# A change to a kernel

A Trainium2 kernel in raw Bass. Each change is traced through the code before it is run; then its result is given, and at the end why.

## The inputs

From the reference program:

~~~python
kernel_name = 'mk_seq_preln_d1_jaxref_r8_daf3a8'
~~~

The reference program's inputs, by name, type and shape:

~~~text
L0_attn_x: float32 [1, 2048, 256]
L0_attn_global_tokens: float32 [1, 16, 256]
L0_attn_ln_scale: float32 [256]
L0_attn_ln_bias: float32 [256]
L0_attn_Wq: float32 [256, 256]
L0_attn_Wk: float32 [256, 256]
L0_attn_Wv: float32 [256, 256]
L0_attn_Wo: float32 [256, 256]
L0_ffn_gate_w: float32 [64, 256]
L0_ffn_w_gate: float32 [64, 176, 256]
L0_ffn_w_up: float32 [64, 176, 256]
L0_ffn_w_down: float32 [64, 256, 176]
L0_ffn_sh_gate: float32 [352, 256]
L0_ffn_sh_up: float32 [352, 256]
L0_ffn_sh_down: float32 [256, 352]
~~~

## The kernel

This version passes the check below. Parts that the changes do not touch are left out, as marked.

~~~python
from contextlib import ExitStack
from itertools import groupby
import concourse.bass as bass
from concourse import mybir
F32 = mybir.dt.float32
BF16 = mybir.dt.bfloat16
I32 = mybir.dt.int32
U32 = mybir.dt.uint32
ALU = mybir.AluOpType
ACT = mybir.ActivationFunctionType
AX = mybir.AxisListType
P = 128
T, D = 2048, 256
NT = T // P
DC = D // P
# ... lines 16 to 20 left out
RG = 4
NJ = H // RG
HV = HD + 1
EX, TOPK, F, FS = 64, 6, 176, 352
CAP = 2 * ((T * TOPK + EX - 1) // EX)
MAIN = 256
TPE = CAP // P
FT = F - P
W1C = 2 * P + 64 + FT
META = D
# ... lines 31 to 37 left out
UN = 4
# ... lines 39 to 50 left out
AHEAD = 12
# ... lines 52 to 56 left out
RANKS = [r for first, end in RUNS for r in range(first, end)]
HALF = [BY_RANK[r] for r in RANKS]
KEY = 1 << 18
WSLOT = 2 * W1C + 2 * D
class Step:
    def __init__(self, off, i=None, coef=0):
        self.off, self.i, self.coef = off, i, coef
    def __add__(self, n):
        return Step(self.off + n, self.i, self.coef)
    def __sub__(self, n):
        return self + -n
    def times(self, per, n=0):
        const = per * self.off + n
        return const if self.i is None else self.i * (per * self.coef) + const
    def turn(self, per, n=0, ring=UN):
        const = per * (self.off // ring) + n
        return const if self.i is None else self.i * (per * self.coef // ring) + const
    @property
    def slot(self):
        return self.off % UN
    @property
    def odd(self):
        return self.off % 2
    def first(self, n=1):
        return self.i is None and self.off < n
def build(nc, x, glob, ln_s, ln_b, wq, wk, wv, wo, gate, w1, w2, shg, shu, shd, out):
    rows = nc.dram_tensor("expert_rows", (EX * CAP, ROW), F32, kind="Internal").ap()
    acc_b = nc.dram_tensor("acc_b", (T, D), F32, kind="Internal").ap()
    with ExitStack() as ctx:
        def sb(name, shape, dt=F32):
            return ctx.enter_context(nc.sbuf_tensor(name, shape, dt))
        def sem(name):
            return ctx.enter_context(nc.semaphore(name))
        def sem2(name, n=2):
            return [sem(f"{name}{j}") for j in range(n)]
        PS = ctx.enter_context(nc.psum_tensor("PS", [P, 8, 512], F32))
        passed = sem("passed")
        def hold(e, sm, value):
            e.wait_ge(sm, value)
            if not isinstance(value, int):
                e.sem_inc(passed, 1)
# ... lines 98 to 106 left out
        wq_s, wk_s, wv_s, wo_s = (sb(n, [P, DC, D]) for n in ("wq_s", "wk_s", "wv_s", "wo_s"))
# ... lines 108 to 110 left out
        shd_s = sb("shd_s", [P, 3, D])
        XN = sb("XN", [P, 2, D])
# ... lines 113 to 132 left out
        SMX = sb("SMX", [P, NT * D])
        SM = SMX[:, 0:2 * H * NK].rearrange("p (t h k) -> p t h k", t=2, h=H)
        XA = SMX[:, 0:NTL * D].rearrange("p (t d) -> p t d", t=NTL)
        smax = sb("smax", [P, 2, H])
        PT = sb("PT", [P, RG, NJ, P])
        rden = sb("rden", [P, H])
        AO = sb("AO", [P, 2, D])
        AOT = sb("AOT", [P, 2, DC, P])
        X1 = sb("X1", [P, NT, D])
# ... lines 142 to 153 left out
        half = sb("half", [P, TOPK // 2, EX], BF16)
# ... lines 155 to 160 left out
        slot = sb("slot", [P, UN, TOPK], I32)
# ... lines 162 to 178 left out
        TH = sb("TH", [P, FC, P])
        SG1 = sb("SG1", [P, FC, P])
        SH = sb("SH", [P, FC, P])
        TH2 = sb("TH2", [P, FC, 2 * P])
        SG2 = sb("SG2", [P, FC, 2 * P])
        SH2 = sb("SH2", [P, FC, 2 * P])
        W1 = sb("W1", [P, UN, DC, W1C])
        W2 = sb("W2", [P, UN, 2, D])
        XG = sb("XG", [P, UN, 2, ROW])
        XET = sb("XET", [P, 2, DC, MAIN])
        hit = sb("hit", [P, 2, TOPK])
        wsel = sb("wsel", [P, AHEAD, 2])
# ... lines 191 to 197 stand in the diff
        XB_flat = XB[:, :, :].rearrange("p t d -> p (t d)")
        VW_flat = VW[:, :, :, :, :].rearrange("p u n h v -> p (u n h v)")
        lent = [(XB_flat, k) for k in range(3)] + [(zero[:, :], 0)] + [(SMX[:, :], k) for k in range(3)] + [(VW_flat, 0)]
        def w1_home(j):
            if j < UN:
                return W1[:, j]
            flat, k = lent[j - UN]
            return flat[:, k * WSLOT:k * WSLOT + 2 * W1C].rearrange("p (c n) -> p c n", c=DC)
        def w2_home(j):
            if j < UN:
                return W2[:, j]
            flat, k = lent[j - UN]
            return flat[:, k * WSLOT + 2 * W1C:(k + 1) * WSLOT].rearrange("p (t d) -> p t d", t=2)
        W1S = [w1_home(j) for j in range(AHEAD)]
        W2S = [w2_home(j) for j in range(AHEAD)]
# ... lines 213 to 252 left out
        ew_loaded = sem2("ew_loaded", AHEAD)
        w2_doubled = sem("w2_doubled")
        idx_ready = sem("idx_ready")
        xg_loaded = sem2("xg_loaded", UN)
        dve_e = sem("dve_e")
        et_done, et_evac = sem("et_done"), sem("et_evac")
        gu_done, gt_done = sem("gu_done"), sem("gt_done")
        silu_ready, h_ready = sem("silu_ready"), sem("h_ready")
        dn_done, y_ready = sem("dn_done"), sem("y_ready")
# ... lines 262 to 265 left out
        S_ps = PS[:, 0:4, 0:NJ * NK].rearrange("p g (j k) -> p g j k", j=NJ)
        SM_v = SM[:, :, :, :].rearrange("p t (g j) k -> p t g j k", g=RG)
        PT_ps = PS[0:NK, 0:4, :].rearrange("p g (j q) -> p g j q", j=NJ)
        AOT_ps = PS[:, 4, 0:D].rearrange("p (c q) -> p c q", c=DC)
        XT_ps = PS[:, 4, D:2 * D].rearrange("p (c q) -> p c q", c=DC)
        O_ps = PS[:, 4, 0:H * HV].rearrange("p (h v) -> p h v", h=H)
        X2T_ps = PS[:, 5, 0:D].rearrange("p (c q) -> p c q", c=DC)
        gate_ps = PS[:, 5, D:D + EX]
        pos_ps = PS[:, 5, D + EX:D + 2 * EX]
        cnt_ps = PS[:, 5, D + 2 * EX:D + 3 * EX]
        order_ps = PS[:, 5, 0:EX]
        sorted_ps = PS[0:1, 5, EX:2 * EX]
        down_ps = PS[:, 6, 0:D]
        V_ps = PS[:, 6, 0:D]
        WO_ps = PS[:, 6, D:2 * D]
        last_pos_ps = PS[:, 6, 0:EX]
        u_ps = PS[:, 6, 0:FSP].rearrange("p (f t) -> p f t", f=FC)
        Q_ps = PS[:, 7, 0:D].rearrange("p (c q) -> p c q", c=DC)
        K_ps = PS[:, 7, D:2 * D].rearrange("p (c q) -> p c q", c=DC)
        g_ps = PS[:, 7, 0:FSP].rearrange("p (f t) -> p f t", f=FC)
        LB, LP, LC, LD, LE, LF = 1, 2, 3, 4, 5, 6
        def steps(step):
            for j in range(max(LP + NT + NPAIR + 1, NT + LF)):
                step(j)
# ... lines 290 to 295 left out
        def pair_halves():
            yield 0, slice(0, 2)
            yield 1, slice(2, FC)
        def pair_ps(first, h):
            n = (2 - h) * 2 * P
            return PS[:, first + h, 0:n].rearrange("p (f t) -> p f t", t=2 * P)
# ... lines 302 to 305 left out
        def in_flight(engine, step, even):
            if not even:
                for p in range(EX):
                    step(Step(p))
                return
            for p in range(AHEAD):
                step(Step(p))
            with engine.Fori(0, EX // AHEAD - 2) as i:
                for j in range(AHEAD):
                    step(Step(AHEAD + j, i, AHEAD))
            for p in range(AHEAD * (EX // AHEAD - 1), EX):
                step(Step(p))
        def rest_in_flight(engine, step):
            with engine.Fori(0, EX // AHEAD) as i:
                for j in range(AHEAD):
                    step(Step(EX + j, i, AHEAD))
            for p in range(EX + EX // AHEAD * AHEAD, 2 * EX):
                step(Step(p))
        def has(e, end):
            return e.i is not None or 0 <= e.off < end
# ... lines 326 to 329 left out
        def moved(half):
            return (half + 15) // 16 * 16
        def home(e):
            return e.off % AHEAD
        def y_home(e):
            return e.off % YS
        def y_uses(j, end=EX):
            return (end - 1 - j) // YS + 1
        def adds_before(e, nt):
            return e.turn(32, 0, YS) if nt == 2 else e.turn(16, 16 * y_uses(y_home(e)), YS)
        def sums_before(e, nt):
            return e.times(2) if nt == 2 else e.times(1, EX)
# ... lines 342 to 351 left out
        def _(sp):
# ... lines 353 to 368 left out
            def weights(e, j):
                sp.dma_start(W1S[j], w1[bass.ds(e, 1)].rearrange("e p c n -> p (e c) n")).then_inc(ew_loaded[j], 16)
                sp.dma_start(W2S[j][:, 0, :], w2[bass.ds(e, 1), 0:P].rearrange("e p n -> p (e n)")).then_inc(ew_loaded[j], 16)
                sp.dma_start(W2S[j][0:FT, 1, :], w2[bass.ds(e, 1), P:F].rearrange("e p n -> p (e n)"))\
                  .then_inc(ew_loaded[j], 16)
            slots = rows.rearrange("(e s) r -> e s r", e=EX)
            def expert_rows(e, j, first, nt, half=P):
                h = moved(half)
                sp.dma_start(XG[0:h, j, 0:nt, :],
                             slots[bass.ds(e, 1), first:first + nt * h, :].rearrange("e (p t) r -> p (e t) r", t=nt))\
                  .then_inc(xg_loaded[j], 16)
            def expert(p):
                return sp.value_load(ids[0:1, bass.ds(p, 1)], min_val=0, max_val=EX - 1)
            def step(s):
                a = s
                if live(a):
                    sp.wait_ge(v_evac, a + 1)
                    if a >= UN:
                        sp.wait_ge(pv_done, RG * (a - UN + 1))
                    v = a % UN
                    sp.dma_start(VW[WIN:WK, v, 0], VS[0:BLK, a % UN]).then_inc(vw_loaded[v], 16)
                    sp.dma_start(VW[0:WK, v, 1], VS[BLK - WIN:P, a % UN]).then_inc(vw_loaded[v], 16)
                    if a > 0:
                        sp.dma_start(VW[0:WIN, v, 0], VS[P - WIN:P, (a - 1) % UN]).then_inc(vw_loaded[v], 16)
                if s == LF + 2:
                    for j in range(UN):
                        weights(j, j)
                if s == 2 * LF:
                    for t in range(TPE):
                        sp.wait_ge(tile_zeroed[t], 16 * ZN)
                    sp.wait_ge(b_ready, 16)
            steps(step)
# ... lines 401 to 403 left out
            sp.wait_ge(routed, 1)
            for j in range(UN):
                expert_rows(j, j, 0, 2)
            for j in range(FIXED, AHEAD - 2):
                weights(expert(j), j)
            full = sp.value_load(crowded[0:1, 0:1], min_val=0, max_val=T)
            with sp.If(full < 1):
                for p in range(EX - UN):
                    sp.wait_ge(et_done, p + 1)
                    sp.wait_ge(idx_ready, p + 1)
                    n = p + UN
                    expert_rows(expert(n), n % UN, 0, 2, HALF[n])
                    if p < 2:
                        weights(expert(AHEAD - 2 + p), AHEAD - 2 + p)
                    if p + AHEAD < EX:
                        sp.wait_ge(dn_done, p + 1)
                        weights(expert(p + AHEAD), p % AHEAD)
            with sp.Else():
                for j in range(AHEAD - 2, AHEAD):
                    weights(expert(j), j)
                with sp.Fori(0, EX // AHEAD - 1) as i:
                    for j in range(AHEAD):
                        hold(sp, et_done, i * AHEAD + (j + 1))
                        hold(sp, idx_ready, i * AHEAD + (j + 1))
                        expert_rows(expert(i * AHEAD + (j + UN)), j % UN, 0, 2)
                        hold(sp, dn_done, i * AHEAD + (j + 1))
                        weights(expert(i * AHEAD + (j + AHEAD)), j)
                for p in range(EX - EX % AHEAD - AHEAD, EX - UN):
                    sp.wait_ge(et_done, p + 1)
                    sp.wait_ge(idx_ready, p + 1)
                    expert_rows(expert(p + UN), p % UN, 0, 2)
                    if p + AHEAD < EX:
                        sp.wait_ge(dn_done, p + 1)
                        weights(expert(p + AHEAD), p % AHEAD)
                def rest(p, j):
                    hold(sp, idx_ready, p + (EX - UN + 1))
                    hold(sp, dn_done, p + (EX - UN + 1))
                    e = expert(p)
                    expert_rows(e, j % UN, MAIN, 1)
                    weights(e, j % AHEAD)
                with sp.Fori(0, EX // AHEAD) as i:
                    for j in range(AHEAD):
                        rest(i * AHEAD + j, EX + j)
                for p in range(EX - EX % AHEAD, EX):
                    rest(p, EX + p)
                sp.wait_ge(order_ready, 1)
            sp.wait_ge(adds_closed, 1)
            sp.dma_start(XA[:, :, :], tokens(out, NT - NTL, NTL)).then_inc(rest_loaded, 16)
# ... lines 452 to 458 left out
        def _(pe):
            def warm(n):
                for _ in range(n):
                    pe.matmul(PS[0:WK, 5, 0:P], ident[:, 0:WK], ident[:, :], start=True, stop=True)
            pe.wait_ge(ident_ready, 1)
            warm(WARM[0])
            def global_keys():
                pe.wait_ge(gkv_loaded, 16 * 3)
                for c in range(DC):
                    for d in range(DC):
                        mm = pe.matmul(PS[:, 0, c * G:(c + 1) * G], wk_s[:, d, c * P:(c + 1) * P], gT[:, d, :],
                                       start=(d == 0), stop=(d == DC - 1))
                mm.then_inc(glob_done, 1)
            def global_values():
                for d in range(DC):
                    mm = pe.matmul(PS[WK:NK, 5, 0:D], gT[:, d, :], wv_s[:, d, :], start=(d == 0), stop=(d == DC - 1),
# ... lines 475 to 490 left out
            def step(s):
                a, b1, b2, c, d1, d2, e1, e2 = (s - k for k in (0, LB, LP, LC, LD, LE, LE, LF))
                if live(b1):
# ... lines 494 to 500 left out
                    for half in range(2):
                        for k in range(DC):
                            for w in range(NB):
                                for g in (2 * half, 2 * half + 1):
                                    r = slice(32 * g, 32 * g + 32)
# ... lines 506 to 519 left out
                if live(a):
# ... lines 521 to 535 left out
                    elif a < LP:
# ... lines 537 to 621 left out
                if live(b2):
# ... lines 623 to 628 left out
                    for n in range(RG):
                        pe.wait_ge(pt_evac, RG * b2 + n + 1)
                        for k in range(DC):
                            for e in range(2):
                                h = 8 * k + 2 * n + e
                                for q in range(NB):
                                    mm = pe.matmul(O_ps[q * BLK:(q + 1) * BLK, h, :],
                                                   PT[0:NK, n, NB * k + q, e * BLK:(e + 1) * BLK],
# ... lines 637 to 662 left out
            def pair_down(p):
# ... lines 664 to 669 left out
                for t in range(2):
                    for f in range(FC):
                        mm = pe.matmul(PS[:, ps, t * D:(t + 1) * D], hid[:, f, t * P:(t + 1) * P], shd_s[:, f, :],
                                       start=(f == 0), stop=(f == FC - 1))
                mm.then_inc(d2_done, 1)
            for s in range(NT + 1):
                step(s)
# ... lines 677 to 715 left out
            def values():
                pe.wait_ge(aot_evac, B)
                pe.wait_ge(vw_loaded[B % UN], vw_all(B))
                for n in range(RG):
                    pe.wait_ge(pt_evac, RG * B + n + 1)
                    for k in range(DC):
                        for e in range(2):
                            h = 8 * k + 2 * n + e
                            for q in range(NB):
                                mm = pe.matmul(O_ps[q * BLK:(q + 1) * BLK, h, :],
                                               PT[0:NK, n, NB * k + q, e * BLK:(e + 1) * BLK],
# ... lines 727 to 775 left out
            def experts(nt, end, half):
                def rows_t(e):
                    h = half(e)
                    pe.wait_ge(xg_loaded[e.slot], e.turn(16, 16))
                    if not e.first(2):
                        pe.wait_ge(et_evac, e.times(1, -1))
                    for t in range(nt):
                        for d in range(DC):
                            mm = pe.transpose(PS[:, e.odd, d * MAIN + t * h:d * MAIN + (t + 1) * h],
                                              XG[0:h, e.slot, t, d * P:(d + 1) * P], ident[0:h, 0:h])
                    mm.then_inc(et_done, 1)
                def hidden(e):
                    j, q, n = home(e), e.odd, nt * half(e)
                    pe.wait_ge(ew_loaded[j], e.turn(48, 48, AHEAD))
                    pe.wait_ge(et_evac, e.times(1, 1))
                    if not e.first(2):
                        pe.wait_ge(h_ready, e.times(2, -2))
                    for u in range(2):
                        for d in range(DC):
                            mm = pe.matmul(PS[:, 2 + q, u * MAIN:u * MAIN + n], W1S[j][:, d, u * P:(u + 1) * P],
                                           XET[:, q, d, 0:n], start=(d == 0), stop=(d == DC - 1))
                    mm.then_inc(gu_done, 1)
                    for d in range(DC):
# ... lines 799 to 830 stand in the diff
                rows_t(Step(0))
# ... lines 832 to 838 stand in the diff
                pair_up(NPAIR, pair_halves())
                pair_gate(NPAIR + 1)
                pair_down(NPAIR)
                pair_up(NPAIR + 1, pair_halves())
                pair_down(NPAIR + 1)
            with pe.If(full < 1):
                experts(2, EX, graded_half)
                closing()
            with pe.Else():
                experts(2, EX, even_half)
                experts(1, 2 * EX, even_half)
# ... lines 850 to 852 left out
        def _(act):
# ... lines 854 to 868 left out
            def globals_in():
                act.wait_ge(glob_done, 1)
                gk = PS[:, 0, 0:DC * G].rearrange("p (c g) -> p c g", c=DC)
# ... lines 872 to 881 left out
            def pt_copies(b, first):
                for n in (first, first + 1):
# ... lines 884 to 886 left out
                    act.copy(PT[0:NK, n], PT_ps[:, n]).then_inc(pt_evac, 1)
# ... lines 888 to 900 left out
            def step(s):
                a, b1, b2, c, d1, d2, e1 = (s - k for k in (0, LB, LP, LC, LD, LE, LE))
                if s == LF + 1:
                    na = T // P * D // 4
# ... lines 905 to 970 left out
            for s in range(NT + 1):
                step(s)
# ... lines 973 to 1006 left out
                pair_tanh(p)
            act.wait_ge(order_ready, 1)
            full = act.value_load(crowded[0:1, 0:1], min_val=0, max_val=T)
            def experts(nt, end, half):
                def silus(e):
                    q, n = e.odd, nt * half(e)
                    act.wait_ge(gu_done, e.times(1, 1))
                    if not e.first(2):
                        act.wait_ge(h_ready, e.times(2, -2))
                    act.activation(SL[:, q, 0, 0:n], PS[:, 2 + q, 0:n], ACT.Silu).then_inc(silu_ready, 1)
                    act.wait_ge(gt_done, e.times(1, 1))
                    act.activation(SL[0:FT, q, 1, 0:n], PS[0:FT, TAIL[q], 0:n], ACT.Silu).then_inc(silu_ready, 1)
                def weighted(e):
                    h = half(e)
                    act.wait_ge(dn_done, e.times(1, 1))
                    act.wait_ge(idx_ready, e.times(1, 1))
                    if not e.first(YS):
                        act.wait_ge(y_stored[y_home(e)], adds_before(e, nt))
                    for t in range(nt):
                        act.mul(YE[0:h, y_home(e), t, :], PS[0:h, 5 + t, e.odd * D:(e.odd + 1) * D],
                                wsel[0:h, home(e), t:t + 1]).then_inc(y_ready, 1)
                def doubled(e):
# ... lines 1029 to 1047 stand in the diff
                    for h, fs in pair_halves():
                        act.wait_ge(g2_done, 2 * p + h + 1)
                        if p > NPAIR:
                            act.wait_ge(sh2_ready, 2 * (p - 1) + h + 1)
                        elif p > 0:
                            act.wait_ge(sg2_ready, 2 * (p - 1) + h + 1)
                        act.activation(TH2[:, fs, :], pair_ps(0, h), ACT.Silu).then_inc(th2_ready, 1)
            with act.If(full < 1):
                experts(2, EX, graded_half)
                closing()
            with act.Else():
                experts(2, EX, even_half)
# ... lines 1060 to 1063 left out
        def _(dve):
# ... lines 1065 to 1071 left out
            class Chain:
                def __init__(self, sem, s, per, base=0):
                    self.sem, self.s, self.per, self.n, self.base = sem, s, per, 0, base
                def __call__(self, ins, held=False):
                    self.n += 1
                    ins.then_inc(self.sem, 1)
                    value = self.s.times(self.per, self.base + self.n)
                    if held:
                        hold(dve, self.sem, value)
                    else:
                        dve.wait_ge(self.sem, value)
                def end(self):
# ... lines 1084 to 1095 left out
            def global_values():
                dve.wait_ge(glob_done, 2)
                for t in range(UN):
                    for k in range(NB):
                        i = dve.tensor_copy(VW[WK:NK, t, k, :, 0:HD], PS[WK:NK, 5, 0:D].rearrange("p (h v) -> p h v", h=H))
# ... lines 1101 to 1118 left out
            def residual(c):
# ... lines 1120 to 1123 left out
                signal(dve.scalar_tensor_tensor(out=x1, in0=x1, scalar=res_scale[:, c:c + 1], in1=WO_ps,
                                                op0=ALU.mult, op1=ALU.add), x1_ready, c + 1)
# ... lines 1126 to 1130 left out
            def weights(d2):
                wts = XR[:, d2 % UN, META + TOPK:META + 2 * TOPK]
                dve.wait_ge(gexp_ready, d2 + 1)
                link(dve.scalar_tensor_tensor(out=wsum[:, :], in0=gsum[:, :], scalar=1e-20, in1=esum[:, :],
                                              op0=ALU.mult, op1=ALU.add))
                link(dve.reciprocal(winv[:, :], wsum[:, :]))
                dve.tensor_scalar(wts, etop[:, :], winv[:, 0:1], None, ALU.mult).then_inc(wts_ready, 1)
            def marks(d2, ps=pos_ps):
                dve.wait_ge(pos_done, d2 + 1)
                signal(dve.tensor_tensor(hotp[:, :, :], hot[:, d2 % 2],
                                         ps.unsqueeze(1).broadcast_to([P, TOPK, EX]), ALU.mult), pos_read, d2 + 1)
            def choice(d1):
# ... lines 1143 to 1146 left out
                dve.tensor_scalar(gmax[:, :], top[:, 0:1], -1.0, None, ALU.mult).then_inc(gmax_ready, 1)
                signal(dve.max_index(topi[:, :], top[:, :], gate_ps), topi_ready, d1 + 1)
            def slots(d2):
                link(dve.tensor_reduce(place[:, :], hotp[:, :, :], AX.X, ALU.add))
                link(dve.tensor_scalar(over[:, :], place[:, :], float(CAP - 1), float(BIG), ALU.is_gt, ALU.mult))
                link(dve.scalar_tensor_tensor(out=slotf[:, :], in0=XR[:, d2 % UN, META:META + TOPK], scalar=float(CAP),
                                              in1=place[:, :], op0=ALU.mult, op1=ALU.add))
                if d2 >= UN:
                    dve.wait_ge(slot_stored[d2 % UN], 96 * (d2 // UN))
                signal(dve.tensor_tensor(slot[:, d2 % UN, :], slotf[:, :], over[:, :], ALU.add), slot_ready, d2 + 1)
            def lists(d1):
# ... lines 1158 to 1164 left out
                link(dve.tensor_tensor(half[:, :, :], hot[:, d1 % 2, 0:n, :], hot[:, d1 % 2, n:2 * n, :], ALU.add))
                link(dve.tensor_tensor(half[:, 0, :], half[:, 0, :], half[:, 1, :], ALU.add))
                signal(dve.tensor_tensor(M[:, d1 % 2, :], half[:, 0, :], half[:, 2, :], ALU.add), m_ready, d1 + 1)
            def rows(c):
# ... lines 1169 to 1172 left out
                dve.tensor_scalar(XR[:, c % UN, 0:D], X1[:, c, :], mv3[:, 0:1], rstd3[:, 0:1],
                                  ALU.subtract, ALU.mult).then_inc(x2_ready, 1)
            def attended(b2):
# ... lines 1176 to 1179 left out
                dve.tensor_tensor(AO[:, b2 % 2, :].rearrange("p (h v) -> p h v", h=H), O_ps[:, :, 0:HD],
                                  rden[:, :].unsqueeze(2).broadcast_to([P, H, HD]), ALU.mult).then_inc(ao_ready, 1)
            def step(s):
                b1, b2, c, d1, d2, e1, e2 = (s - k for k in (LB, LP, LC, LD, LE, LE, LF))
                if live(b1):
# ... lines 1185 to 1189 left out
                    for g in range(RG):
# ... lines 1191 to 1197 left out
                        dve.scalar_tensor_tensor(out=sm, in0=sp_, scalar=SM_SCALE,
                                                 in1=mk,
                                                 op0=ALU.mult, op1=ALU.add).then_inc(s_read, 1)
# ... lines 1201 to 1204 left out
                if live(b1):
                    for k in range(2):
# ... lines 1207 to 1209 left out
                        h = slice(8 * k, 8 * k + 8)
                        dve.tensor_reduce(smax[:, b1 % 2, h], SM[:, b1 % 2, h, :], AX.X, ALU.max, negate=True)\
                           .then_inc(max_ready, 1)
                if live(b1) and b1 + 2 in BY_DVE:
# ... lines 1214 to 1216 left out
                    dve.tensor_scalar(XN[:, n % 2, :], X1[:, n, :], scale1[:, n:n + 1], shift1[:, n:n + 1],
                                      ALU.mult, ALU.add).then_inc(xn_by_dve, 1)
# ... lines 1219 to 1226 left out
                if early(e1):
# ... lines 1228 to 1230 left out
                    dve.scalar_tensor_tensor(out=SG1[:, :, :], in0=TH[:, :, :], scalar=1.0, in1=g_ps,
                                             op0=ALU.add, op1=ALU.mult).then_inc(sg_ready, 1)
                if live(c):
                    residual(c)
                if live(d2):
                    weights(d2)
# ... lines 1237 to 1245 left out
                if early(e1):
# ... lines 1247 to 1250 left out
                    dve.scalar_tensor_tensor(out=SH[:, :, :], in0=SG1[:, :, :], scalar=0.5, in1=u_ps,
                                             op0=ALU.mult, op1=ALU.mult).then_inc(sh_mul, 1)
                if live(b2):
                    attended(b2)
            def pair_add(p):
                dve.wait_ge(d2_done, p + 1)
                for t in range(2):
                    b = NL + 2 * p + t
                    dve.scalar_tensor_tensor(out=X1[:, b, :], in0=PS[:, pair_home(p)[1], t * D:(t + 1) * D],
                                             scalar=res_shift[:, b:b + 1], in1=X1[:, b, :],
                                             op0=ALU.add, op1=ALU.add).then_inc(sh_add, 1)
            def pair_product(p):
                for h, fs in pair_halves():
# ... lines 1264 to 1266 left out
                    dve.scalar_tensor_tensor(out=SG2[:, fs, :], in0=TH2[:, fs, :], scalar=1.0, in1=pair_ps(0, h),
                                             op0=ALU.add, op1=ALU.mult).then_inc(sg2_ready, 1)
            def pair_hidden(p):
                for h, fs in pair_halves():
# ... lines 1271 to 1274 left out
                    dve.scalar_tensor_tensor(out=pair_home(p)[0][:, fs, :], in0=SG2[:, fs, :], scalar=0.5, in1=pair_ps(2, h),
                                             op0=ALU.mult, op1=ALU.mult).then_inc(sh2_ready, 1)
            for s in range(NT + 1):
                step(s)
            B = NT - 1
            weights(B - 3)
# ... lines 1281 to 1287 left out
            weights(B - 2)
# ... lines 1289 to 1296 left out
            weights(B - 1)
# ... lines 1298 to 1304 left out
            weights(B)
# ... lines 1306 to 1310 left out
            def ranks():
# ... lines 1312 to 1314 left out
                link(dve.tensor_tensor(diag[:, :], cnt_ps[0:EX, :], eye, ALU.mult))
                link(dve.tensor_reduce(count_e[:, :], diag[:, :], AX.X, ALU.add))
                link(dve.scalar_tensor_tensor(out=key_row[:, :], in0=cnt_ps[0:EX, :], scalar=float(EX), in1=tie[:, :],
                                              op0=ALU.mult, op1=ALU.add))
                link(dve.tensor_tensor(diag[:, :], key_row[:, :], eye, ALU.mult))
# ... lines 1320 to 1342 left out
            def experts(nt, end, half):
                def choices(e):
                    h = moved(half(e))
                    j, k = e.slot, home(e)
                    link = Chain(dve_e, e, NE)
                    dve.wait_ge(xg_loaded[j], e.turn(16, 16))
                    if nt == 1:
                        dve.wait_ge(y_stored[y_home(e)], adds_before(e, nt))
                    elif not e.first(AHEAD):
                        dve.wait_ge(y_stored[y_home(e)], e.turn(32, -32, YS))
                    idx, wts = (XG[0:h, j, 0:nt, META + n * TOPK:META + (n + 1) * TOPK] for n in range(2))
                    token = XG[0:h, j, 0:nt, META + 2 * TOPK]
                    hh = hit[0:h, 0:nt, :]
                    which = e if nt == 2 else e - EX
                    link(dve.scalar_tensor_tensor(out=hh, in0=idx, scalar=by_rank[0:h, bass.ds(which.times(1), 1)], in1=wts,
                                                  op0=ALU.is_equal, op1=ALU.mult))
                    link(dve.tensor_reduce(wsel[0:h, k, 0:nt], hh, AX.X, ALU.add))
                    link(dve.tensor_scalar(lost[0:h, 0:nt], token, 0.0, float(BIG), ALU.is_equal, ALU.mult))
                    dve.scalar_tensor_tensor(out=dest[0:h, k, 0:nt], in0=lost[0:h, 0:nt], scalar=-1.0, in1=token,
                                             op0=ALU.add, op1=ALU.add).then_inc(idx_ready, 1)
                    link.end()
                def rows_t(e):
                    n = nt * half(e)
                    dve.wait_ge(et_done, e.times(1, 1))
                    if not e.first(2):
                        dve.wait_ge(gt_done, e.times(1, -1))
                    dve.tensor_copy(XET[:, e.odd, :, 0:n],
                                    PS[:, e.odd, :].rearrange("p (c n) -> p c n", c=DC)[:, :, 0:n]).then_inc(et_evac, 1)
# ... lines 1371 to 1396 stand in the diff
                if nt == 2:
                    pair_add(NPAIR - 2)
# ... lines 1399 to 1408 stand in the diff
                for h, fs in pair_halves():
                    dve.wait_ge(th2_ready, 2 * p + h + 1)
                    dve.wait_ge(u2_done, 2 * p + h + 1)
                    dve.tensor_tensor(hid[:, fs, :], TH2[:, fs, :], pair_ps(2, h), ALU.mult).then_inc(sh2_ready, 1)
            def closing():
                dve.wait_ge(d2_done, NPAIR)
                tail_product(NPAIR)
                tail_product(NPAIR + 1)
                dve.wait_ge(rest_loaded, 32)
                dve.wait_ge(out_filled, 16 * 3)
                signal(dve.tensor_tensor(X1[:, NT - NTL:NT, :], XA[:, :, :], XB[:, 0:NTL, :], ALU.add), rest_summed, 1)
# ... lines 1420 to 1430 left out
        def _(pool):
# ... lines 1432 to 1443 left out
            def norms(first, n):
                r = slice(first, first + n)
                mean, var, p = mv1[:, r, 0], mv1[:, r, 1], power[:, 0:n]
                pool.wait_ge(var1_ready, first + n)
                link(pool.tensor_scalar(vt1[:, r], var, 1.0 + LN_EPS, LN_EPS * LN_EPS, ALU.mult, ALU.add))
                pool.tensor_scalar(neg1[:, r], mean, -1.0, None, ALU.mult)
                link(pool.tensor_tensor(scale1[:, r], vt1[:, r], p, ALU.pow))
                pool.tensor_tensor(shift1[:, r], neg1[:, r], scale1[:, r], ALU.mult).then_inc(norm_ready, 1)
            def residual_norms(first, n):
                r = slice(first, first + n)
# ... lines 1454 to 1456 left out
                pool.tensor_tensor(res_shift[:, r], neg1[:, r], rt1[:, r], ALU.mult)
# ... lines 1458 to 1482 left out
            def order_constants():
# ... lines 1484 to 1487 left out
                pool.tensor_scalar(tie[:, 0:FIXED], tie[:, 0:FIXED], float(KEY), None, ALU.mult)
# ... lines 1489 to 1494 left out
                for rank_0, end in RUNS:
                    n = end - rank_0
# ... lines 1497 to 1501 left out
            def step(s):
                b1, c, d1, d2 = s - LB, s - LC, s - LD, s - LE
                def root(c):
                    pool.wait_ge(var_ready, c + 1)
                    if c > 0:
                        pool.wait_ge(x2_ready, c)
                    pool.tensor_tensor(rstd3[:, :], veps[:, :], power[:, 0:1], ALU.pow).then_inc(rstd_ready, 1)
                if live(c) and c < NT - 1:
                    root(c)
                if s == LF + 3:
                    order_constants()
                if c * 2 in range(ZN):
                    for k in (2 * c, 2 * c + 1):
                        zero_piece(pool, 2, k).then_inc(tile_zeroed[2], 16)
                if live(d1):
                    if d1 >= UN:
                        pool.wait_ge(slot_stored[d1 % UN], 96 * (d1 // UN))
                    pool.tensor_copy(XR[:, d1 % UN, META + 2 * TOPK:META + 2 * TOPK + 1], token1[:, d1:d1 + 1])\
                        .then_inc(token_ready, 1)
                if live(d2):
                    pool.wait_ge(pos_done, d2 + 1)
                    pool.wait_ge(m_ready, d2 + 1)
                    if d2 > 0:
                        pool.wait_ge(macc_ready, d2)
                    pool.tensor_tensor(Macc[:, :], Macc[:, :], M[:, d2 % 2, :], ALU.add).then_inc(macc_ready, 1)
                    if d2 < TPE:
                        pool.wait_ge(tile_zeroed[d2], 16 * ZN)
                    pool.wait_ge(slot_ready, d2 + 1)
                    pool.wait_ge(wts_ready, d2 + 1)
                    pool.wait_ge(token_ready, d2 + 1)
                    if live(b1 + 1):
                        pool.wait_ge(s_done, 2 * (b1 + 2))
                    elif b1 >= NT:
                        pool.wait_ge(pv_done, RG * NT)
                    for k in range(TOPK):
                        if c == NT - 1 and k == TOPK // 2:
                            root(c)
                        pool.indirect_dma_start(rows, bass.IndirectOffsetOnAxis(ap=slot[:, d2 % UN, k:k + 1], axis=0),
                                                XR[:, d2 % UN, :], None, bounds_check=EX * CAP - 1,
                                                oob_is_err=False).then_inc(slot_stored[d2 % UN], 16)
            steps(step)
# ... lines 1543 to 1553 left out
            def added(e, target, nt, h):
                for t in range(nt):
                    hold(pool, y_ready, sums_before(e, nt) + (t + 1))
                    pool.indirect_dma_start(target, bass.IndirectOffsetOnAxis(ap=dest[0:h, home(e), t:t + 1], axis=0),
                                            YE[0:h, y_home(e), t, :], None, bounds_check=T - 1, oob_is_err=False,
                                            compute_op=ALU.add).then_inc(y_stored[y_home(e)], 16)
            def main(e, h):
                hold(pool, idx_ready, e.times(1, 1))
                if not e.first(2):
                    before = e - 2
                    hold(pool, y_stored[y_home(before)], before.turn(32, 32, YS))
                elif e.odd:
                    pool.wait_ge(out_filled, 16 * 3)
                added(e, out if e.odd else acc_b, 2, h)
# ... lines 1568 to 1571 left out
            def rest(e):
                hold(pool, idx_ready, e.times(1, 1))
                before = e - 1
                hold(pool, y_stored[y_home(before)], before.turn(16, 16 * y_uses(y_home(before)) + 16, YS))
# ... lines 1576 to 1583 left out
            def fold():
                def piece(v):
                    return v[0:(NT - NTL) * P, :].rearrange("(p n) d -> p (n d)", p=P).rearrange("p (k w) -> p k w", w=4 * D)
# ... lines 1587 to 1589 left out
            with pool.Else():
                in_flight(pool, main_even, True)
                landed(2)
                rest_in_flight(pool, rest)
# ... lines 1594 to 1598 left out
def kernel(**inputs):
# ... lines 1600 to 1606 left out
    w1 = _np.zeros((EX, D, W1C), wg.dtype)
    w1[:, :, 0:P] = wg[:, :, 0:P]
    w1[:, :, P:2 * P] = wu[:, :, 0:P]
    w1[:, :, 2 * P:2 * P + FT] = wg[:, :, P:F]
    w1[:, :, 2 * P + 64:W1C] = wu[:, :, P:F]
    data = [
        ("x", a["L0_attn_x"].reshape(T, D)), ("glob", a["L0_attn_global_tokens"].reshape(G, D).T),
# ... lines 1614 to 1626 left out
    args.append(nc.dram_tensor("out", (T, D), F32, kind="ExternalOutput").ap())
    build(nc, *args)
    r = _run(nc, [arrays], core_ids=[0])
    return r.results[0]["out"].reshape(1, T, D)
~~~

## The check

Each version is built for the chip and then run in the instruction-level simulator with its race detector on. The run must end, and the outputs must be finite and agree with the reference within bounds. A version can fail by a data race, a semaphore race, a deadlock, NaN or inf, wrong values, a read of memory that it has not written, or a refusal by the build. The simulator fills memory that was never written with NaN and refuses most reads of bytes that still belong to an earlier tile.

## Change 1, to the kernel above

~~~diff
--- before.py
+++ after.py
@@ -191,7 +191,7 @@
         lost = sb("lost", [P, 2])
         dest = sb("dest", [P, AHEAD, 2], I32)
         SL = sb("SL", [P, 2, 2, MAIN])
-        HE = sb("HE", [P, 2, 2, MAIN])
+        HE = PT[:, :, :, :].rearrange("p g j q -> p (g j q)").rearrange("p (u t n) -> p u t n", u=UN, t=2)
         YE = sb("YE", [P, YS, 2, D])
         zero = sb("zero", [P, ZW])
         XB = sb("XB", [P, NT, D])
@@ -799,32 +799,52 @@
                         mm = pe.matmul(PS[0:W1C - 2 * P, TAIL[q], 0:n], W1S[j][:, d, 2 * P:W1C], XET[:, q, d, 0:n],
                                        start=(d == 0), stop=(d == DC - 1))
                     mm.then_inc(gt_done, 1)
+                def down_head(e, opens):
+                    j, h = home(e), half(e)
+                    c = slice(e.odd * D, (e.odd + 1) * D)
+                    for t in range(nt):
+                        pe.matmul(PS[0:h, 5 + t, c], HE[:, e.slot, 0, t * h:(t + 1) * h], W2S[j][:, 0, :],
+                                  start=opens, stop=False)
+                def down_tail(e, closes):
+                    j, h = home(e), half(e)
+                    c = slice(e.odd * D, (e.odd + 1) * D)
+                    for t in range(nt):
+                        r = slice(64 * t, 64 * t + FT)
+                        mm = pe.matmul(PS[0:h, 5 + t, c], HE[r, e.slot, 1, t * h:(t + 1) * h], W2S[j][r, 1, :],
+                                       start=False, stop=closes)
+                    mm.then_inc(dn_done, 1)
                 def down(e):
-                    j, q, h = home(e), e.odd, half(e)
                     pe.wait_ge(h_ready, e.times(2, 2))
-                    if nt == 2:
-                        pe.wait_ge(w2_doubled, e.times(1, 1))
+                    pe.wait_ge(y_ready, sums_before(e, nt))
+                    down_head(e, True)
+                    down_tail(e, True)
+                def down_two(e):
+                    pe.wait_ge(h_ready, e.times(2, 4))
+                    pe.wait_ge(w2_doubled, e.times(1, 2))
                     if not e.first():
                         pe.wait_ge(y_ready, sums_before(e, nt))
-                    c = slice(q * D, (q + 1) * D)
-                    for t in range(nt):
-                        pe.matmul(PS[0:h, 5 + t, c], HE[:, q, 0, t * h:(t + 1) * h], W2S[j][:, 0, :], start=True, stop=False)
-                    for t in range(nt):
-                        r = slice(64 * t, 64 * t + FT)
-                        mm = pe.matmul(PS[0:h, 5 + t, c], HE[r, q, 1, t * h:(t + 1) * h], W2S[j][r, 1, :],
-                                       start=False, stop=True)
-                    mm.then_inc(dn_done, 1)
-                def step(e):
+                    down_head(e, True)
+                    down_head(e + 1, False)
+                    down_tail(e, False)
+                    down_tail(e + 1, True)
+                def step_one(e):
                     if has(e + 1, end):
                         hidden(e + 1)
                     if has(e + 2, end):
                         rows_t(e + 2)
                     down(e)
+                def step(e):
+                    if has(e + 2, end):
+                        hidden(e + 2)
+                    if has(e + 4, end):
+                        rows_t(e + 4)
+                    if e.odd:
+                        down_two(e - 1)
                 if nt == 1:
                     rows_t(Step(EX))
                     rows_t(Step(EX + 1))
                     hidden(Step(EX))
-                    rest_in_flight(pe, step)
+                    rest_in_flight(pe, step_one)
                     return
                 pair_down(NPAIR - 2)
                 pe.wait_ge(sg2_ready, 2 * NPAIR)
@@ -832,7 +852,10 @@
                 rows_t(Step(1))
                 pair_down(NPAIR - 1)
                 hidden(Step(0))
+                rows_t(Step(2))
                 pe.wait_ge(sh_add, NT - NTL)
+                hidden(Step(1))
+                rows_t(Step(3))
                 in_flight(pe, step, half is even_half)
             def closing():
                 pair_gate(NPAIR)
@@ -1029,19 +1052,25 @@
                     j = home(e)
                     act.wait_ge(ew_loaded[j], e.turn(48, 48, AHEAD))
                     act.copy(W2S[j][64:64 + FT, 1, :], W2S[j][0:FT, 1, :]).then_inc(w2_doubled, 1)
-                def step(e):
+                def step_one(e):
                     if has(e + 1, end):
                         silus(e + 1)
                     weighted(e)
-                    if nt == 2 and has(e + 2, end):
+                def step(e):
+                    if has(e + 2, end):
+                        silus(e + 2)
                         doubled(e + 2)
+                    if e.odd:
+                        weighted(e - 1)
+                        weighted(e)
                 if nt == 1:
                     silus(Step(EX))
-                    rest_in_flight(act, step)
+                    rest_in_flight(act, step_one)
                     return
                 doubled(Step(0))
                 doubled(Step(1))
                 silus(Step(0))
+                silus(Step(1))
                 in_flight(act, step, half is even_half)
             def closing():
                 for p in range(NPAIR, NPAIR + NTP):
@@ -1371,26 +1400,29 @@
                 def product(e):
                     q, n = e.odd, nt * half(e)
                     dve.wait_ge(silu_ready, e.times(2, 1))
-                    if not e.first(2):
-                        dve.wait_ge(dn_done, e.times(1, -1))
-                    dve.tensor_tensor(HE[:, q, 0, 0:n], SL[:, q, 0, 0:n], PS[:, 2 + q, MAIN:MAIN + n], ALU.mult)\
+                    if not e.first(UN):
+                        dve.wait_ge(dn_done, e.times(1, 1 - UN))
+                    dve.tensor_tensor(HE[:, e.slot, 0, 0:n], SL[:, q, 0, 0:n], PS[:, 2 + q, MAIN:MAIN + n], ALU.mult)\
                        .then_inc(h_ready, 1)
                 def tail_products(e):
                     q, h = e.odd, half(e)
                     dve.wait_ge(silu_ready, e.times(2, 2))
                     for t in range(nt):
                         c = slice(t * h, (t + 1) * h)
-                        i = dve.tensor_tensor(HE[64 * t:64 * t + FT, q, 1, c], SL[0:FT, q, 1, c],
+                        i = dve.tensor_tensor(HE[64 * t:64 * t + FT, e.slot, 1, c], SL[0:FT, q, 1, c],
                                               PS[64:64 + FT, TAIL[q], c], ALU.mult)
                     i.then_inc(h_ready, 1)
+                lead = nt
+                def ahead(e):
+                    if has(e, end):
+                        product(e)
+                    if has(e + lead, end):
+                        rows_t(e + lead)
+                    if has(e, end):
+                        tail_products(e)
+                        choices(e)
                 def step(e):
-                    if has(e + 1, end):
-                        product(e + 1)
-                    if has(e + 2, end):
-                        rows_t(e + 2)
-                    if has(e + 1, end):
-                        tail_products(e + 1)
-                        choices(e + 1)
+                    ahead(e + nt)
                 first = Step(0 if nt == 2 else EX)
                 rows_t(first)
                 rows_t(first + 1)
@@ -1399,10 +1431,13 @@
                     pair_add(NPAIR - 1)
                 choices(first)
                 product(first)
-                tail_products(first)
                 if nt == 1:
+                    tail_products(first)
                     rest_in_flight(dve, step)
                 else:
+                    rows_t(first + 2)
+                    tail_products(first)
+                    ahead(first + 1)
                     in_flight(dve, step, half is even_half)
             def tail_product(p):
                 hid = pair_home(p)[0]
~~~

### Trace

1. Hunks in order.
- HE stops being its own SBUF tensor and becomes a view of PT, indexed by slot (UN=4) instead of parity.
- PE: `down` is split into `down_head` and `down_tail`. `down_two` handles an even/odd pair in banks 5 and 6 with one start per bank. `step` now runs `hidden(e + 2)`, `rows_t(e + 4)`, then `down_two(e - 1)` on odd e. `step_one` keeps the old order for nt=1.
- PE prologue: adds `rows_t(Step(2))`, `hidden(Step(1))`, `rows_t(Step(3))`.
- ACT: `silus(e + 2)`, `doubled(e + 2)`, and two `weighted` calls on odd e; the prologue adds `silus(Step(1))`.
- DVE: `product` and `tail_products` write HE by slot, the dn_done wait becomes `e.times(1, 1 - UN)`, and the new `ahead` runs nt ahead. The prologue adds `rows_t(first + 2)` and `ahead(first + 1)`.
- SP and Pool are untouched.

2. HE on PT, size. The index `h = 8 * k + 2 * n + e` gives H=16, so NJ=4. PT holds 4·4·128 = 2048 floats per partition and HE takes 4·2·256 = 2048. The sizes match, and SBUF use shrinks.

3. HE on PT, ordering. Can the first `product(0)` overwrite PT before `values()` reads it? The product waits on silu_ready 1, which ACT raises after gu_done 1, which PE attaches to a matmul issued after `values()`. The Trainium skill's TensorE page says matmuls complete in program order. ACT's PT copies precede those reads through pt_evac. `product` writes all 128 partitions of half 0. The tails write partitions 0..47 and 64..111 of half 1, which are exactly the rows `down_tail` reads. This is closed.

4. HE slot reuse. `product(4)` writes slot 0 and waits dn_done ≥ 4+1-4 = 1, which is down(0). `product(5)` waits for 2. Those counts cover the previous tenant. For nt=1, `product(64)` waits dn_done ≥ 61, covering expert 60 in slot 0.

5. PSUM bits in `down_two`. `down_head(e, True)` clears bank 5 and bank 6 over the quadrants of half(e). `down_head(e + 1, False)` then finds clear bits in the other D columns and overwrites. Both tails accumulate. The PSUM page of the Trainium skill allows this when columns are disjoint and the second group's quadrants lie inside the cleared ones. With even_half that holds if the halves are equal. With graded_half it needs HALF[e+1] to reach no further quadrant than HALF[e], and RUNS and BY_RANK are left out. This point stays unresolved.

6. Evacuation of banks 5 and 6. `down_two(e)` waits y_ready ≥ 2e, so for e=2 it waits for 4, meaning both t of experts 0 and 1. ACT reads only after dn_done reaches its count. dn_done 1 is raised by expert 0's tail while expert 1's tail still follows in the same banks. May ACT's `weighted(0)` read bank 5 while PE runs `down_tail(e + 1)`? ACT waits only `dn_done, e.times(1, 1)` = 1. Nothing else printed in `weighted` waits for dn_done 2: idx_ready 1 says nothing of PE's `down_tail(e + 1)`. This overlap of a ScalarE read with a TensorE write in one bank and quadrant is possible once execution gets there. Whether it gets there is tested next.

7. PE order over the first trips: rows_t(0), rows_t(1), hidden(0), rows_t(2), hidden(1), rows_t(3). Step 0 gives hidden(2), rows_t(4). Step 1 gives hidden(3), rows_t(5), down_two(0). The first dn_done increment therefore comes after rows_t(5).

8. Inputs needed up to there.
- rows_t(2) needs et_evac 1, and xg_loaded[2]=16 from the initial four loads.
- DVE runs rows_t(0), rows_t(1), choices(0), product(0), rows_t(2), tail(0), then product(1), rows_t(3), tail(1), choices(1). Its rows_t(2) needs gt_done 1, which hidden(0) gives. Its rows_t(3) needs et_done 4 and gt_done 2, both issued by PE before step 0.
- hidden(2) needs et_evac 3 and h_ready 2. hidden(3) needs et_evac 4 and h_ready 4. All are reachable.
- rows_t(4) needs xg_loaded[0] ≥ 32.

9. What does SP supply? In the `full < 1` branch at p=0, `sp.wait_ge(et_done, 1)` and `sp.wait_ge(idx_ready, 1)` are met, `expert_rows(expert(4), 0, ...)` goes out, then weights for position 10. Next, `p + AHEAD < EX` is 12 < 64, so `sp.wait_ge(dn_done, 1)`. Only after it does p=1 issue `expert_rows(expert(5), 1, ...)`.

10. PE at rows_t(5): `pe.wait_ge(xg_loaded[e.slot], e.turn(16, 16))` is slot 1, value 16·(5//4)+16 = 32. xg_loaded[1] stands at 16 from the initial load of position 1. The printed incrementer is `expert_rows` on SP, and its next use of slot 1 is the p=1 load behind dn_done ≥ 1. PE raises dn_done first in down_two(0), behind rows_t(5). PE waits for SP and SP waits for PE.

11. Does the old order show why this never arose? It ran rows_t(2), down(0), rows_t(3), down(1), rows_t(4), down(2), rows_t(5), so dn_done stood at 3 when slot 1's second load was needed. Now rows_t(5) stands before the first down.

12. Else branch: at j=0, SP's Fori issues expert_rows(4), then `hold(sp, dn_done, 1)`, then at j=1 the load of position 5. PE's `in_flight` with even_half runs the same steps 0 and 1. The same cycle closes, so the branch taken does not matter.

13. Does the overlap of step 6 come first? It requires dn_done ≥ 1, which is never reached. The uncertain quadrants of step 5 also lie in down_two, which is never issued. HE's new alias is ordered. The forecast is that the run stops with PE on xg_loaded[1] ≥ 32 and SP on dn_done ≥ 1, on every schedule.

Verdict before the run: it deadlocks (chance of passing: 2 in 100).

### Result

The version deadlocked.

~~~text
DeadlockException: Deadlock detected!
simulate(): machine quiescent with 5 timeline(s) still parked — deadlock:
  Core 0: SP waits for PE, PE waits for SP.
  The program has branches, so an instruction said to be still to come may never run.
  Core 0: SP is stuck at I-361 (TensorLoad, kernel.py:381): dn_done (Sem217) is 0 and must be >= 1. PE I-6566 (Matmult, kernel.py:813) would add 1, but comes 11 instructions after I-6554, where PE is stuck; 119 more instructions would add to it.
  Core 0: PE is stuck at I-6554 (EventSemaphore, just before kernel.py:784): xg_loaded1 (Sem207) is 16 and must be >= 32. SP I-399 (DMACopy, kernel.py:377) would add 16, but comes 14 instructions after I-361, where SP is stuck; 24 more instructions would add to it.
  Core 0: ACT is stuck at I-10231 (EventSemaphore, just before kernel.py:1049): dn_done (Sem217) is 0 and must be >= 1. PE I-6566 (Matmult, kernel.py:813) would add 1, but comes 11 instructions after I-6554, where PE is stuck; 119 more instructions would add to it.
  Core 0: DVE is stuck at I-13074 (EventSemaphore, just before kernel.py:1398): et_done (Sem211) is 5 and must be >= 6. PE I-6558 (Matmult, kernel.py:784) would add 1, but comes 4 instructions after I-6554, where PE is stuck; 114 more instructions would add to it.
  Core 0: PL is stuck at I-16320 (RegisterMove, just before kernel.py:1592): y_ready (Sem218) is 0 and must be >= 1. ACT I-10232 (Activation, kernel.py:1049) would add 1, but comes 1 instruction after I-10231, where ACT is stuck; 223 more instructions would add to it.
~~~

## Trying a fix

Step 10 found it: PE's xg_loaded1, 16 against 32, and SP's dn_done, 0 against 1, are its two waits. A repair must put `down_two(e - 1)` before `rows_t(e + 4)`; SP's order can stay. Steps 6 and 5 then become reachable, so evacuation and head order need guarding too.

~~~diff
--- before.py
+++ after.py
@@ -824,6 +824,6 @@
                     if not e.first():
                         pe.wait_ge(y_ready, sums_before(e, nt))
-                    down_head(e, True)
-                    down_head(e + 1, False)
+                    for k, m in enumerate(sorted((e, e + 1), key=half, reverse=True)):
+                        down_head(m, k == 0)
                     down_tail(e, False)
                     down_tail(e + 1, True)
@@ -837,8 +837,8 @@
                     if has(e + 2, end):
                         hidden(e + 2)
+                    if e.odd:
+                        down_two(e - 1)
                     if has(e + 4, end):
                         rows_t(e + 4)
-                    if e.odd:
-                        down_two(e - 1)
                 if nt == 1:
                     rows_t(Step(EX))
@@ -1042,5 +1042,5 @@
                 def weighted(e):
                     h = half(e)
-                    act.wait_ge(dn_done, e.times(1, 1))
+                    act.wait_ge(dn_done, e.times(1, 2 - e.odd if nt == 2 else 1))
                     act.wait_ge(idx_ready, e.times(1, 1))
                     if not e.first(YS):
~~~

`down_two(0)` needs only products 0 and 1, so dn_done reaches 2 before `rows_t(5)`, and each later odd load follows likewise. ACT now reads banks 5 and 6 only after both tails, and the wider head clears every quadrant of its pair. Both tails come from one `down_two`, so the higher count adds no cycle. The remaining risk lies in left-out waits, such as those of `pair_down` in `closing`, and in the value of `YS`. Chance of passing: 80 in 100.

The patched version passed the check.

The pass confirms that the cycle is gone (the patched version was not run on a chip). The order change cures it; PE gives up `rows_t(e + 4)` ahead of `down_two(e - 1)` on odd steps. The forecast's "needs only products 0 and 1" is false: `down_two` also waits `w2_doubled, e.times(1, 2)`. The ACT wait cures step 6's overlap. The sorted heads guard against left-out `RUNS` and `BY_RANK`; no hunk ran alone. The "must" in the try is too strong: SP could instead have issued the rows of p=1 before its wait for dn_done 1, since those rows need only et_done 2 and idx_ready 2.

## Why change 1 failed

What decides it is in the code: the wait at the head of each queue stands before the increment that the other queue needs. In the old PE order dn_done was already 3 when `rows_t(5)` came, which protected the same SP lines. No timing breaks the cycle, so a chip would hang too (not run).

Step 6 is a second fault with its own rule. The Trainium skill's PSUM page has a ScalarE read and a TensorE write in one bank and quadrant at the same time collide, even at disjoint columns. So either the reader of a pair waits for the count of the pair's last writer, or that writer waits until the read is done. Before the change `down` waited `y_ready, sums_before(e, nt)`, so every earlier expert was evacuated before the next one wrote these banks.

The trace in hindsight. The forecast of the trace was right. Steps 7, 9 and 10 decided it. The message also has et_done at 5, which is `rows_t(0)` to `rows_t(4)`, as step 7 orders them.

Step 12's `Else` cycle follows from the printed holds, but the message does not name that branch. Step 5 rested on the left-out RUNS and BY_RANK, and the failing run never reached it. The patched version opens each pair with the wider head.

No run shows the overlap of step 6: the failing run never reached it. In the patched version `2 - e.odd` makes the even expert wait for e+2, the whole pair.

To carry over. When one engine's loop is reordered to run further ahead, list the new order of its waits and first increments, and walk the unchanged producer queue against it for the first trips. When two results share a PSUM bank and quadrant, check that the read of one cannot overlap the write of the other: the reader waits for the second one's count, or the second writer waits for the reader.
